# A change to a kernel

A Trainium2 kernel in Tile for eight cores. Each change is traced through the code before it is run; then its result is given, and at the end why.

## The inputs

From the reference program:

~~~python
kernel_name = 'mk_adj_resnorm_d4_adj_r2_878009'
~~~

The reference program's inputs, by name, type and shape, before any split over the cores:

~~~text
x: bfloat16 [64, 128, 256]
adj: bfloat16 [64, 128, 128]
nodemask: bfloat16 [64, 128]
L0_gnn_W1: bfloat16 [512, 256]
L0_gnn_b1: bfloat16 [512]
L0_gnn_gamma: bfloat16 [512]
L0_gnn_beta: bfloat16 [512]
L0_gnn_W2: bfloat16 [256, 512]
L0_gnn_b2: bfloat16 [256]
L1_gnn_W: bfloat16 [256, 256]
L1_gnn_a: bfloat16 [512, 1]
L2_gnn_W: bfloat16 [256, 256]
L2_gnn_b: bfloat16 [256]
L3_gnn_Wqk: bfloat16 [256, 512]
L3_gnn_Wv: bfloat16 [256, 256]
~~~

## The kernel

This version passes the check below.

~~~python
from contextlib import ExitStack
import concourse.bass as bass
from concourse import mybir
_R = ("core_a", "core_b", "hbm")
EPS = 1e-5
NEG = -9e15
def input_shard_spec():
    return {
        "x": (_R, None, None),
        "adj": (_R, None, None),
        "nodemask": (_R, None),
    }
def cV(n, rate=1, ps=0, ptr=0, acc=0):
    return ((62 if ps else 66) + 60 * ptr + n / rate) / 0.96 + 65 * acc
def cS(n, ps=0, ptr=0, acc=0):
    return ((61 if ps else 112) + n) / 1.2 + 93 * (ptr + acc)
def cP(n):
    return 140 + 1.9 * n
def cT(cols, k):
    return cols * 0.6 + 8 * k
class PS:
    def __init__(self, shape, dt):
        self.shape, self.dt, self.t = shape, dt, None
    def __getitem__(self, i):
        return self.t[i]
class Op:
    __slots__ = ("alts", "r", "w", "deps", "succ", "bl", "npred", "t0", "t1", "eng", "fn", "ready", "bias", "idx", "need", "cand", "cost")
class Plan:
    def __init__(self):
        self.ops, self.wr, self.rd, self.bias = [], {}, {}, 0.0
        self.users = {}
    def op(self, r, w, **alts):
        o = Op()
        o.alts = list(alts.items())
        o.r, o.w = [self._k(k) for k in r], [self._k(k) for k in w]
        o.deps, o.succ, o.bias, o.idx = set(), [], self.bias, len(self.ops)
        for t, s in o.r:
            for q, s2 in self.wr.get(id(t), ()):
                if s is None or s2 is None or s == s2:
                    o.deps.add(q)
            self.rd.setdefault(id(t), []).append((o, s))
        for t, s in o.w:
            for q, s2 in self.wr.get(id(t), []) + self.rd.get(id(t), []):
                if q is not o and (s is None or s2 is None or s == s2):
                    o.deps.add(q)
            self.wr.setdefault(id(t), []).append((o, s))
        for t in {id(t): t for t, _ in o.r + o.w}.values():
            if isinstance(t, PS):
                self.users.setdefault(id(t), []).append(o)
        self.ops.append(o)
        return o
    @staticmethod
    def _k(k):
        return k if isinstance(k, tuple) else (k, None)
    LAT = {"T": 260, "V": 140, "S": 140, "P": 140, "D": 2500}
    PRICE = {"V": 0.8, "S": 0.4, "P": 0.1}
    def link(self):
        for o in self.ops:
            for d in o.deps:
                d.succ.append(o)
            o.need = [t for t in {id(t): t for t, _ in o.r + o.w}.values() if isinstance(t, PS)]
            m = min(a[1][0] for a in o.alts)
            o.cand = [(e, c, fn, 0.0 if len(o.alts) == 1 else 0.5 * (c - m) + self.PRICE[e] * c) for e, (c, fn) in o.alts]
        for o in reversed(self.ops):
            c = min(a[1][0] for a in o.alts)
            o.bl = c + max((s.bl + self.LAT.get(o.alts[0][0], 0) for s in o.succ), default=0.0)
    def run(self, stagger, slot, alloc=None, nbanks=8):
        LAT = self.LAT
        free = {}
        bank_free, busy = [0.0] * nbanks, [False] * nbanks
        bank_of, left = {}, {k: len(v) for k, v in self.users.items()}
        for o in self.ops:
            o.npred, o.ready = len(o.deps), 0.0
        avail = [o for o in self.ops if not o.npred]
        end = 0.0
        while avail:
            best = None
            fb = sorted(bank_free[i] for i in range(nbanks) if not busy[i])
            for o in avail:
                base = o.ready
                n = sum(id(t) not in bank_of for t in o.need)
                if n:
                    if len(fb) < n:
                        continue
                    base = max(base, fb[n - 1])
                pr = stagger * o.bias - o.bl
                for e, c, fn, pen in o.cand:
                    s = max(base, free.get(e, 0.0))
                    key = ((s + pen) // slot, pr, o.idx)
                    if best is None or key < best[0]:
                        best = (key, o, e, c, fn, s)
            assert best is not None, "no PSUM bank"
            _, o, e, c, fn, s = best
            for t in o.need:
                if id(t) not in bank_of:
                    i = min((i for i in range(nbanks) if not busy[i]), key=lambda i: bank_free[i])
                    busy[i] = True
                    bank_of[id(t)] = i
                    if alloc:
                        t.t = alloc(t.shape, t.dt, i)
            t1 = s + c
            free[e] = t1
            o.eng, o.cost = e, c
            end = max(end, t1)
            if alloc:
                fn()
            avail.remove(o)
            lat = LAT.get(e, 0)
            for q in o.succ:
                q.npred -= 1
                q.ready = max(q.ready, t1 + lat)
                if not q.npred:
                    avail.append(q)
            for t in o.need:
                left[id(t)] -= 1
                if not left[id(t)]:
                    i = bank_of[id(t)]
                    busy[i] = False
                    bank_free[i] = t1 + lat
        return end
def kernel(tc, ins, outs):
    nc = tc.nc
    f32, bf = mybir.dt.float32, mybir.dt.bfloat16
    A = mybir.AluOpType
    F = mybir.ActivationFunctionType
    X = mybir.AxisListType.X
    V, S, P, T = nc.vector, nc.scalar, nc.gpsimd, nc.tensor
    out = outs[0]
    NG, G = 8, 2
    NB = NG // G
    N = G * 128
    pl = Plan()
    op = pl.op
    with ExitStack() as st:
        sb = st.enter_context(tc.tile_pool(name="sb", bufs=1))
        pp = st.enter_context(tc.tile_pool(name="pp", bufs=1, space=bass.MemoryType.PSUM))
        def tl(shape, dt, name):
            return sb.tile(shape, dt, name=name, tag=name)
        def ps(shape, dt=f32):
            return PS(shape, dt)
        def alloc(shape, dt, i):
            return pp.tile(shape, dt, name=f"ps{i}", tag=f"ps{i}")
        adj0 = tl([128, G, 128], bf, "adj0")
        adjr = tl([128, NG - G, 128], bf, "adjr")
        x0 = tl([128, G, 256], bf, "x0")
        xr = tl([128, NG - G, 256], bf, "xr")
        w1n = tl([128, 4, 256], bf, "w1n")
        w2n = tl([128, 2, 512], bf, "w2n")
        small = tl([24, 128], bf, "small")
        b2B = tl([128, 256], bf, "b2B")
        bgB = tl([128, 256], bf, "bgB")
        wg1 = tl([128, 2, 256], bf, "wg1")
        wg2 = tl([128, 2, 256], bf, "wg2")
        wqk = tl([128, 2, 512], bf, "wqk")
        wv = tl([128, 2, 256], bf, "wv")
        def load(eng, t0, dst, src, key=None):
            q = {nc.sync: "D", nc.scalar: "S", P: "P"}[eng]
            eng.dma_start(out=dst, in_=src)
            return t0
        def ready(key, t):
            o = op([], [key], D0=(t, lambda: None))
            return o
        def arrives(t, *tiles):
            for x_ in tiles:
                o = op([], [x_], **{f"L{len(pl.ops)}": (t, lambda: None)})
        idf = tl([128, 128], f32, "idf")
        P.memset(idf[:], 0.0)
        P.affine_select(out=idf[:], in_=idf[:], compare_op=A.not_equal, fill=1.0, base=0,
                        pattern=[[-1, 128]], channel_multiplier=1)
        warm = tl([128, 1], f32, "warm")
        V.memset(warm[:], 0.0)
        S.activation(out=warm[:], in_=warm[:], func=F.Exp)
        nc.sync.dma_start(out=adj0[:], in_=ins["adj"][0:G].rearrange("g n m -> n g m"))
        nc.scalar.dma_start(out=small[0:4, :], in_=ins["L0_gnn_b1"].rearrange("(c p) -> c p", p=128))
        nc.scalar.dma_start(out=small[4:12, :], in_=ins["nodemask"][:, :])
        nc.sync.dma_start(out=x0[:], in_=ins["x"][0:G].rearrange("g n d -> n g d"))
        P.dma_start(out=small[12:16, :], in_=ins["L0_gnn_gamma"].rearrange("(c p) -> c p", p=128))
        P.dma_start(out=small[16:20, :], in_=ins["L0_gnn_beta"].rearrange("(c p) -> c p", p=128))
        nc.scalar.dma_start(out=small[20:24, :], in_=ins["L1_gnn_a"].rearrange("(c p) o -> c (p o)", p=128))
        nc.sync.dma_start(out=w1n[:], in_=ins["L0_gnn_W1"].rearrange("(c p) d -> p c d", p=128))
        P.dma_start(out=b2B[:], in_=ins["L0_gnn_b2"][:].partition_broadcast(128))
        nc.sync.dma_start(out=adjr[:], in_=ins["adj"][G:NG].rearrange("g n m -> n g m"))
        nc.scalar.dma_start(out=w2n[:], in_=ins["L0_gnn_W2"].rearrange("(c p) d -> p c d", p=128))
        nc.sync.dma_start(out=xr[:], in_=ins["x"][G:NG].rearrange("g n d -> n g d"))
        nc.sync.dma_start(out=wg1[:], in_=ins["L1_gnn_W"].rearrange("(c p) d -> p c d", p=128))
        nc.sync.dma_start(out=wg2[:], in_=ins["L2_gnn_W"].rearrange("(c p) d -> p c d", p=128))
        P.dma_start(out=bgB[:], in_=ins["L2_gnn_b"][:].partition_broadcast(128))
        nc.sync.dma_start(out=wqk[:], in_=ins["L3_gnn_Wqk"].rearrange("(c p) d -> p c d", p=128))
        nc.sync.dma_start(out=wv[:], in_=ins["L3_gnn_Wv"].rearrange("(c p) d -> p c d", p=128))
        arrives(1800, adj0)
        arrives(3000, small, x0)
        arrives(4000, w1n, b2B)
        arrives(5000, w2n)
        arrives(5500, adjr)
        arrives(6500, xr)
        arrives(7000, wg1)
        arrives(8000, wg2, bgB)
        arrives(9000, wqk, wv)
        idb = tl([128, 128], bf, "idb")
        id2 = tl([128, 128], bf, "id2")
        ones = tl([128, 128], bf, "ones")
        nhalf = tl([128, 8], f32, "nhalf")
        cn = tl([128, 1], bf, "cn")
        V.memset(cn[:], -1.0 / 256)
        cm = tl([128, 2, 256], bf, "cm")
        V.tensor_copy(out=idb[:], in_=idf[:])
        V.memset(ones[:], 1.0)
        P.memset(nhalf[:], -0.5)
        V.tensor_scalar(out=id2[:], in0=idf[:], scalar1=2.0, scalar2=None, op0=A.mult)
        P.memset(cm[:], -1.0 / 256)
        for k in range(2):
            V.tensor_scalar(out=cm[:, k, k * 128:(k + 1) * 128], in0=idf[:], scalar1=1.0 / 256, scalar2=None, op0=A.subtract)
        arrives(1000, idf, idb, id2, ones, nhalf, cn)
        arrives(2500, cm)
        smT = tl([128, 24], f32, "smT")
        p = ps([128, 24], bf)
        op([small, idb], [p], T=(60, lambda p=p: T.transpose(p[:], small[:], idb[:24, :24])))
        op([p], [smT], V=(cV(24, 1, 1), lambda p=p: V.tensor_copy(out=smT[:], in_=p[:])))
        B1, MK, GA, BE, AA = 0, 4, 12, 16, 20
        def col(i, n):
            return smT[:, i:i + n]
        def bc(ap, n):
            return ap.unsqueeze(2).to_broadcast([128, ap.shape[1], n])
        def adj_g(b, g):
            return adj0[:, g, :] if b == 0 else adjr[:, (b - 1) * G + g, :]
        def adj_b(b):
            return adj0[:] if b == 0 else adjr[:, (b - 1) * G:b * G, :]
        def x_g(b, g):
            return x0[:, g, :] if b == 0 else xr[:, (b - 1) * G + g, :]
        def x_b(b):
            return x0[:] if b == 0 else xr[:, (b - 1) * G:b * G, :]
        def evac(dst, dkey, src, skey, n, rate=1, r=()):
            op([skey, *r], [dkey], S=(cS(n, 1), lambda: S.copy(out=dst(), in_=src())),
               V=(cV(n, rate, 1), lambda: V.tensor_copy(out=dst(), in_=src())))
        def scaled(dst, src, dkey, pairs, n, r=()):
            dt_, st_, sc_ = dst, src, pairs
            def onP():
                P.tensor_tensor(out=dt_(), in0=st_(), in1=bc(sc_(), n), op=A.mult)
            def onV():
                for g in range(G):
                    V.tensor_scalar(out=dt_()[:, g, :], in0=st_()[:, g, :], scalar1=sc_()[:, g:g + 1], scalar2=None, op0=A.mult)
            op(list(r), [dkey], P=(cP(G * n), onP), V=(G * cV(n, 4, 0, 1), onV))
        idg = idb[:].unsqueeze(1).to_broadcast([128, G, 128])
        AD = [dict() for _ in range(NB)]
        D = [dict() for _ in range(NB)]
        W = {}
        def adj_prep(b):
            src = adj0 if b == 0 else adjr
            pT = ps([128, G, 128], bf)
            def f():
                for g in range(G):
                    T.transpose(pT[:, g, :], adj_g(b, g), idb[:])
            op([src, idb], [pT], T=(cT(N, G), f))
            adjT = tl([128, G, 128], bf, f"adjT{b}")
            HT = tl([128, G, 128], bf, f"HT{b}")
            H = tl([128, G, 128], bf, f"H{b}")
            op([pT], [HT], V=(cV(N, 2, 1), lambda: V.tensor_scalar(out=HT[:], in0=pT[:], scalar1=0.0, scalar2=None, op0=A.not_equal)))
            evac(lambda: adjT[:], adjT, lambda: pT[:], pT, N, 2)
            op([src], [H], V=(cV(N, 4), lambda: V.tensor_scalar(out=H[:], in0=adj_b(b), scalar1=0.0, scalar2=None, op0=A.not_equal)))
            pc = ps([128, 2, G])
            def f():
                for g in range(G):
                    T.matmul(pc[:, 0, g:g + 1], H[:, g, :], ones[:, 0:1], start=True, stop=True)
                    T.matmul(pc[:, 1, g:g + 1], HT[:, g, :], adjT[:, g, 0:1], start=True, stop=True)
            op([H, HT, adjT, ones], [pc], T=(2 * G * 40, f))
            mx = tl([128, 2, G], f32, f"mx{b}")
            rc = tl([128, 2, G], f32, f"rc{b}")
            Dn = tl([128, G], f32, f"Dn{b}")
            op([pc], [mx], V=(cV(4, 1, 1), lambda: V.tensor_scalar(out=mx[:], in0=pc[:], scalar1=1.2e-38, scalar2=None, op0=A.max)))
            op([mx], [rc], V=(cV(16), lambda: V.reciprocal(out=rc[:], in_=mx[:])))
            op([pc, rc], [Dn], V=(cV(4, 1, 1), lambda: V.scalar_tensor_tensor(
                out=Dn[:], in0=pc[:, 1, :], scalar=0.0, in1=rc[:, 1, :], op0=A.is_gt, op1=A.mult)))
            HBT = tl([128, G, 128], bf, f"HBT{b}")
            HD = tl([128, G, 128], bf, f"HD{b}")
            scaled(lambda: HBT[:], lambda: HT[:], HBT, lambda: rc[:, 0, :], 128, [HT, rc])
            scaled(lambda: HD[:], lambda: H[:], HD, lambda: Dn[:], 128, [H, Dn])
            pH = ps([128, G, 128], bf)
            def f():
                for g in range(G):
                    T.transpose(pH[:, g, :], HD[:, g, :], idb[:])
            op([HD, idb], [pH], T=(cT(N, G), f))
            HDT = tl([128, G, 128], bf, f"HDT{b}")
            evac(lambda: HDT[:], HDT, lambda: pH[:], pH, N, 2)
            pP = ps([128, G, 128])
            def f():
                for g in range(G):
                    T.matmul(pP[:, g, :], HBT[:, g, :], HDT[:, g, :], start=True, stop=True)
            op([HBT, HDT], [pP], T=(cT(N, G), f))
            PT = tl([128, G, 128], bf, f"PT{b}")
            evac(lambda: PT[:], PT, lambda: pP[:], pP, N)
            AD[b].update(adjT=adjT, HT=HT, PT=PT)
        def adj_prep2(b):
            d = AD[b]
            adjT, HT = d["adjT"], d["HT"]
            nm = tl([128, G, 128], bf, f"nm{b}")
            AT = tl([128, G, 128], bf, f"AT{b}")
            op([adjT], [nm], V=(cV(N, 4), lambda: V.tensor_scalar(out=nm[:], in0=adjT[:], scalar1=0.5, scalar2=NEG, op0=A.is_le, op1=A.mult)))
            op([HT, idb], [AT], V=(cV(N, 2), lambda: V.tensor_tensor(out=AT[:], in0=HT[:], in1=idg, op=A.max)))
            pd = ps([128, G])
            def f():
                for g in range(G):
                    T.matmul(pd[:, g:g + 1], AT[:, g, :], ones[:, 0:1], start=True, stop=True)
            op([AT, ones], [pd], T=(80, f))
            deg = tl([128, G], f32, f"deg{b}")
            dinv = tl([128, G], f32, f"dinv{b}")
            sqd = tl([128, G], f32, f"sqd{b}")
            evac(lambda: deg[:], deg, lambda: pd[:], pd, G)
            op([deg, nhalf], [dinv], P=(700, lambda: P.tensor_tensor(out=dinv[:], in0=deg[:], in1=nhalf[:, 0:G], op=A.pow)))
            op([deg, dinv], [sqd], V=(cV(G), lambda: V.tensor_tensor(out=sqd[:], in0=deg[:], in1=dinv[:], op=A.mult)))
            ATd = tl([128, G, 128], bf, f"ATd{b}")
            dS = tl([128, G, 128], bf, f"dS{b}")
            aM = tl([128, G, 128], bf, f"aM{b}")
            scaled(lambda: ATd[:], lambda: AT[:], ATd, lambda: dinv[:], 128, [AT, dinv])
            def onP():
                P.tensor_tensor(out=dS[:], in0=idg, in1=bc(sqd[:], 128), op=A.mult)
            def onV():
                for g in range(G):
                    V.tensor_scalar(out=dS[:, g, :], in0=idb[:], scalar1=sqd[:, g:g + 1], scalar2=None, op0=A.mult)
            op([idb, sqd], [dS], P=(cP(N), onP), V=(G * cV(128, 4, 0, 1), onV))
            scaled(lambda: aM[:], lambda: adjT[:], aM, lambda: col(MK + b * G, G), 128, [adjT, smT])
            d.update(nm=nm, dinv=dinv, ATd=ATd, dS=dS, aM=aM)
        def prep_L0a():
            w1T = tl([128, 2, 512], bf, "w1T")
            for k in range(2):
                p = ps([128, 512], bf)
                def f(p=p, k=k):
                    for c in range(4):
                        T.transpose(p[:, c * 128:(c + 1) * 128], w1n[:, c, k * 128:(k + 1) * 128], idb[:])
                op([w1n, idb], [p], T=(cT(512, 4), f))
                evac(lambda k=k: w1T[:, k, :], (w1T, k), lambda p=p: p[:], p, 512, 2)
            W["w1T"] = w1T
        def prep_L0b():
            w2T = tl([128, 4, 256], bf, "w2T")
            for h in range(2):
                p = ps([128, 2, 256], bf)
                def f(p=p, h=h):
                    for i in range(2):
                        for k in range(2):
                            T.transpose(p[:, i, k * 128:(k + 1) * 128], w2n[:, k, (2 * h + i) * 128:(2 * h + i + 1) * 128], idb[:])
                op([w2n, idb], [p], T=(cT(512, 4), f))
                evac(lambda h=h: w2T[:, 2 * h:2 * h + 2, :], (w2T, h), lambda p=p: p[:], p, 512, 2)
            gr = tl([128, 8, 128], bf, "gr")
            onesg = ones[:].unsqueeze(1).to_broadcast([128, 4, 128])
            def f():
                P.tensor_tensor(out=gr[:, 0:4, :], in0=onesg, in1=bc(col(GA, 4), 128), op=A.mult)
                P.tensor_tensor(out=gr[:, 4:8, :], in0=onesg, in1=bc(col(BE, 4), 128), op=A.mult)
            def f2():
                for c in range(8):
                    V.tensor_scalar(out=gr[:, c, :], in0=ones[:], scalar1=col(GA + c, 1), scalar2=None, op0=A.mult)
            op([smT, ones], [gr], P=(2 * cP(512), f), V=(8 * cV(128, 4, 0, 1), f2))
            pm = ps([128, 2, 256])
            def f():
                for j in range(2):
                    for c in range(4):
                        T.matmul(pm[:, j, :], gr[:, 4 * j + c, :], w2T[:, c, :], start=(c == 0), stop=(c == 3))
            op([gr, w2T], [pm], T=(cT(2048, 8), f))
            w2x = tl([128, 4, 264], bf, "w2x")
            bwB = tl([128, 256], bf, "bwB")
            wm = tl([128, 256], f32, "wm")
            op([pm], [wm], S=(cS(256, 1), lambda: S.mul(out=wm[:], in_=pm[:, 0, :], mul=1.0 / 512)))
            op([pm], [bwB], S=(cS(256, 1), lambda: S.copy(out=bwB[:], in_=pm[:, 1, :])))
            op([], [(w2x, "m")], P=(200, lambda: P.memset(w2x[:, :, 256:264], 1.0 / 512)))
            for c in range(4):
                op([w2T, smT, wm], [(w2x, c)], V=(cV(256, 1, 0, 1), lambda c=c: V.scalar_tensor_tensor(
                    out=w2x[:, c, 0:256], in0=w2T[:, c, :], scalar=col(GA + c, 1), in1=wm[:], op0=A.mult, op1=A.subtract)))
            b2h = tl([128, 256], bf, "b2h")
            op([b2B], [b2h], V=(cV(256, 4), lambda: V.tensor_scalar(out=b2h[:], in0=b2B[:], scalar1=0.5, scalar2=None, op0=A.mult)))
            W.update(w2x=w2x, bwB=bwB, b2h=b2h)
        def prep_L1():
            p = ps([128, 2, 256], bf)
            def f(p=p):
                for o_ in range(2):
                    for k in range(2):
                        T.transpose(p[:, o_, k * 128:(k + 1) * 128], wg1[:, k, o_ * 128:(o_ + 1) * 128], idb[:])
            op([wg1, idb], [p], T=(cT(512, 4), f))
            wgT = tl([128, 2, 256], bf, "wgT")
            evac(lambda: wgT[:], wgT, lambda p=p: p[:], p, 512, 2)
            ar = tl([128, 4, 128], bf, "ar")
            onesg = ones[:].unsqueeze(1).to_broadcast([128, 4, 128])
            op([smT, ones], [ar], P=(cP(512), lambda: P.tensor_tensor(out=ar[:], in0=onesg, in1=bc(col(AA, 4), 128), op=A.mult)))
            p2 = ps([128, 2, 2, 128])
            def f():
                for k in range(2):
                    for j in range(2):
                        for o_ in range(2):
                            T.matmul(p2[:, k, j, :], wgT[:, o_, k * 128:(k + 1) * 128], ar[:, 2 * j + o_, :], start=(o_ == 0), stop=(o_ == 1))
            op([wgT, ar], [p2], T=(cT(1024, 8), f))
            war = tl([128, 2, 2, 128], bf, "war")
            evac(lambda: war[:], war, lambda: p2[:], p2, 512)
            W["war"] = war
        def prep_L3():
            wqT = tl([128, 4, 256], bf, "wqT")
            for h in range(2):
                p = ps([128, 2, 256])
                def f(p=p, h=h):
                    for i in range(2):
                        c = 2 * h + i
                        for k in range(2):
                            T.matmul(p[:, i, :], wqk[:, k, c * 128:(c + 1) * 128], cm[:, k, :], start=(k == 0), stop=(k == 1))
                op([wqk, cm], [p], T=(cT(1024, 4), f))
                evac(lambda h=h: wqT[:, 2 * h:2 * h + 2, :], (wqT, h), lambda p=p: p[:], p, 512)
            pm = ps([128, 2, 256])
            def f():
                for k in range(2):
                    for c in range(2):
                        T.matmul(pm[:, k, :], wqT[:, c, k * 128:(k + 1) * 128], wqT[:, 2 + c, :], start=(c == 0), stop=(c == 1))
            op([wqT], [pm], T=(cT(1024, 4), f))
            M = tl([128, 2, 256], bf, "M")
            op([pm], [M], S=(cS(512, 1), lambda: S.mul(out=M[:], in_=pm[:], mul=1.0 / 16)),
               V=(cV(512, 1, 1), lambda: V.tensor_scalar(out=M[:], in0=pm[:], scalar1=1.0 / 16, scalar2=None, op0=A.mult)))
            pt = ps([128, 2, 256])
            def f():
                for o_ in range(2):
                    for k in range(2):
                        T.matmul(pt[:, o_, :], wv[:, k, o_ * 128:(o_ + 1) * 128], cm[:, k, :], start=(k == 0), stop=(k == 1))
            op([cm, wv], [pt], T=(cT(1024, 4), f))
            wvT = tl([128, 2, 256], bf, "wvT")
            evac(lambda: wvT[:], wvT, lambda: pt[:], pt, 512)
            pv = ps([128, 2, 256])
            def f():
                for k in range(2):
                    for o_ in range(2):
                        T.matmul(pv[:, k, :], wvT[:, o_, k * 128:(k + 1) * 128], cm[:, o_, :], start=(o_ == 0), stop=(o_ == 1))
            op([cm, wvT], [pv], T=(cT(1024, 4), f))
            wvc = tl([128, 2, 256], bf, "wvc")
            evac(lambda: wvc[:], wvc, lambda: pv[:], pv, 512)
            W.update(M=M, wvc=wvc)
        def ln_stats(b, tag, src, skey, psum):
            stt = tl([128, G, 6], f32, f"st_{tag}{b}")
            mv = tl([128, G, 2], f32, f"mv_{tag}{b}")
            for g in range(G):
                op([skey(g)], [(stt, g)], V=(cV(256, 1, psum), lambda g=g: V.bn_stats(out=stt[:, g, :], in_=src(g))))
            for g in range(G):
                op([(stt, g)], [(mv, g)], V=(75, lambda g=g: V.bn_aggr(out=mv[:, g, :], in_=stt[:, g, :])))
            return mv
        def rstd_of(b, tag, var, key):
            r = tl([128, G], f32, f"r_{tag}{b}")
            ve = tl([128, G], f32, f"ve_{tag}{b}")
            def f():
                P.tensor_scalar(out=ve[:], in0=var(), scalar1=EPS, scalar2=None, op0=A.add)
                P.tensor_tensor(out=r[:], in0=ve[:], in1=nhalf[:, 0:G], op=A.pow)
            op([key, nhalf], [r], P=(900, f))
            return r
        def transposed(b, tag, x):
            p = ps([128, 2, G, 128], bf)
            for g in range(G):
                def f(g=g):
                    for k in range(2):
                        T.transpose(p[:, k, g, :], x[:, g, k * 128:(k + 1) * 128], idb[:])
                op([(x, g), idb], [(p, g)], T=(cT(256, 2), f))
            xT = tl([128, 2, N], bf, f"xT_{tag}{b}")
            evac(lambda: xT[:], xT, lambda: p[:].rearrange("p k g n -> p k (g n)"), p, 2 * N, 2)
            return xT
        def L0(b):
            d, ad = D[b], AD[b]
            PT = ad["PT"]
            xk = x0 if b == 0 else xr
            b2h, w1T, w2x, bwB = W["b2h"], W["w1T"], W["w2x"], W["bwB"]
            xb = tl([128, G, 256], bf, f"xb{b}")
            b2g = b2h[:].unsqueeze(1).to_broadcast([128, G, 256])
            op([xk, b2h], [xb], P=(cP(512), lambda: P.tensor_tensor(out=xb[:], in0=x_b(b), in1=b2g, op=A.add)),
               V=(cV(512, 2), lambda: V.tensor_tensor(out=xb[:], in0=x_b(b), in1=b2g, op=A.add)))
            p1 = ps([128, 2, G, 128])
            def f():
                for k in range(2):
                    for g in range(G):
                        T.matmul(p1[:, k, g, :], x_g(b, g)[:, k * 128:(k + 1) * 128], PT[:, g, :], start=True, stop=True)
            op([xk, PT], [p1], T=(cT(512, 4), f))
            t1 = tl([128, 2, N], bf, f"t1{b}")
            evac(lambda: t1[:], t1, lambda: p1[:].rearrange("p k g n -> p k (g n)"), p1, 512)
            rT = tl([128, 4, N], bf, f"rT{b}")
            for h in range(2):
                p = ps([128, 2, N])
                for i in range(2):
                    c = 2 * h + i
                    def f(p=p, c=c, i=i):
                        for k in range(2):
                            T.matmul(p[:, i, :], w1T[:, k, c * 128:(c + 1) * 128], t1[:, k, :], start=(k == 0), stop=(k == 1))
                    op([w1T, t1], [(p, i)], T=(cT(2 * N, 2), f))
                for i in range(2):
                    c = 2 * h + i
                    op([(p, i), smT], [(rT, c)],
                       S=(cS(N, 1, 1), lambda p=p, c=c, i=i: S.activation(out=rT[:, c, :], in_=p[:, i, :], func=F.Relu, bias=col(B1 + c, 1))),
                       V=(cV(N, 1, 1, 1), lambda p=p, c=c, i=i: V.tensor_scalar(
                           out=rT[:, c, :], in0=p[:, i, :], scalar1=col(B1 + c, 1), scalar2=0.0, op0=A.add, op1=A.max)))
            hv = tl([128, G], f32, f"hv{b}")
            e2 = tl([128, G], f32, f"e2{b}")
            junk = tl([128, G, 128], bf, f"gj{b}")
            qs = []
            for g in range(G):
                p = ps([128, 512])
                def f(p=p, g=g):
                    for c in range(4):
                        T.matmul(p[:, 264:392], rT[:, c, g * 128:(g + 1) * 128], rT[:, c, g * 128:(g + 1) * 128],
                                 start=(c == 0), stop=(c == 3))
                    for c in range(4):
                        T.matmul(p[:, 0:257], rT[:, c, g * 128:(g + 1) * 128], w2x[:, c, 0:257], start=(c == 0), stop=(c == 3))
                op([rT, w2x], [p], T=(cT(4 * 385, 8), f))
                op([p, idf], [(e2, g), (junk, g)], V=(cV(128, 1, 1, 0, 1), lambda p=p, g=g: V.scalar_tensor_tensor(
                    out=junk[:, g, :], in0=p[:, 264:392], scalar=1.0 / 512, in1=idf[:], op0=A.mult, op1=A.mult,
                    accum_out=e2[:, g:g + 1])))
                op([p, (e2, g)], [(hv, g)], V=(130, lambda p=p, g=g: V.scalar_tensor_tensor(
                    out=hv[:, g:g + 1], in0=p[:, 256:257], scalar=p[:, 256:257], in1=e2[:, g:g + 1],
                    op0=A.mult, op1=A.subtract, reverse1=True)))
                qs.append(p)
            rh = rstd_of(b, "h", lambda: hv[:], hv)
            v = tl([128, G, 256], bf, f"v0{b}")
            for g in range(G):
                op([qs[g], rh], [(v, g)],
                   S=(cS(256, 1, 1), lambda g=g: S.activation(out=v[:, g, :], in_=qs[g][:, 0:256], func=F.Copy, scale=rh[:, g:g + 1])),
                   V=(cV(256, 1, 1, 1), lambda g=g: V.tensor_scalar(
                       out=v[:, g, :], in0=qs[g][:, 0:256], scalar1=rh[:, g:g + 1], scalar2=None, op0=A.mult)))
            y = ps([128, G, 256])
            for g in range(G):
                def f(g=g):
                    T.matmul(y[:, g, :], PT[:, g, :], bwB[:], start=True, stop=False)
                    T.matmul(y[:, g, :], id2[:], xb[:, g, :], start=False, stop=False)
                    T.matmul(y[:, g, :], PT[:, g, :], v[:, g, :], start=False, stop=True)
                op([PT, bwB, xb, id2, (v, g)], [(y, g)], T=(cT(768, 3), f))
            mv = ln_stats(b, "l0", lambda g: y[:, g, :], lambda g: (y, g), 1)
            r = rstd_of(b, "l0", lambda: mv[:, :, 1], mv)
            nmr = tl([128, G], f32, f"nmr{b}")
            op([mv, r], [nmr], V=(cV(G), lambda: V.scalar_tensor_tensor(out=nmr[:], in0=mv[:, :, 0], scalar=-1.0, in1=r[:], op0=A.mult, op1=A.mult)))
            x1 = tl([128, G, 256], bf, f"x1{b}")
            for g in range(G):
                op([(y, g), mv, r, nmr], [(x1, g)],
                   S=(cS(256, 1, 2), lambda g=g: S.activation(
                       out=x1[:, g, :], in_=y[:, g, :], func=F.Identity, scale=r[:, g:g + 1], bias=nmr[:, g:g + 1])),
                   V=(cV(256, 1, 1, 2), lambda g=g: V.tensor_scalar(
                       out=x1[:, g, :], in0=y[:, g, :], scalar1=mv[:, g, 0:1], scalar2=r[:, g:g + 1], op0=A.subtract, op1=A.mult)))
            d["x1"] = x1
        def L1(b):
            d, ad = D[b], AD[b]
            x1, war, nm = d["x1"], W["war"], ad["nm"]
            xT = transposed(b, "1", x1)
            p = ps([128, G, 128])
            def f():
                pf = p[:].rearrange("p a b -> p (a b)")
                for k in range(2):
                    T.matmul(pf, war[:, k, 0, :], xT[:, k, :], start=(k == 0), stop=False)
                T.matmul(pf, idb[:], nm[:].rearrange("p a b -> p (a b)"), start=False, stop=False)
                for g in range(G):
                    for k in range(2):
                        T.matmul(p[:, g, :], xT[:, k, g * 128:(g + 1) * 128], war[:, k, 1, :], start=False,
                                 stop=(g == G - 1 and k == 1))
            op([war, xT, nm, idb], [p], T=(cT(3 * N + 4 * 128, 7), f))
            sc = tl([128, G, 128], f32, f"sc{b}")
            op([p], [sc], S=(cS(N, 1), lambda: S.copy(out=sc[:], in_=p[:])))
            mxn = tl([128, G], f32, f"mxn{b}")
            op([p], [mxn], V=(cV(N, 1, 1), lambda: V.tensor_reduce(out=mxn[:], in_=p[:], axis=X, op=A.max, negate=True)))
            nmx = tl([128, G], f32, f"nmx{b}")
            op([mxn], [nmx], V=(cV(G), lambda: V.scalar_tensor_tensor(
                out=nmx[:], in0=mxn[:], scalar=0.2, in1=mxn[:], op0=A.mult, op1=A.min)))
            e = tl([128, G, 128], f32, f"e{b}")
            op([sc], [e], V=(cV(N), lambda: V.scalar_tensor_tensor(out=e[:], in0=sc[:], scalar=0.2, in1=sc[:], op0=A.mult, op1=A.max)))
            at = tl([128, G, 128], bf, f"at{b}")
            sm = tl([128, G], f32, f"sm{b}")
            for g in range(G):
                op([e, nmx], [(at, g), (sm, g)], S=(cS(128, 0, 1, 1), lambda g=g: S.activation(
                    out=at[:, g, :], in_=e[:, g, :], func=F.Exp, bias=nmx[:, g:g + 1], accum_out=sm[:, g:g + 1])))
            rs = tl([128, G], f32, f"rs{b}")
            op([sm], [rs], V=(cV(16), lambda: V.reciprocal(out=rs[:], in_=sm[:])))
            wh = tl([128, G, 256], bf, f"wh{b}")
            pw = ps([128, G, 256])
            def f():
                for g in range(G):
                    for k in range(2):
                        T.matmul(pw[:, g, :], xT[:, k, g * 128:(g + 1) * 128], wg1[:, k, :], start=(k == 0), stop=(k == 1))
            op([xT, wg1], [pw], T=(cT(4 * 256, 4), f))
            for g in range(G):
                op([pw, rs], [(wh, g)],
                   S=(cS(256, 1, 1), lambda g=g: S.activation(out=wh[:, g, :], in_=pw[:, g, :], func=F.Copy, scale=rs[:, g:g + 1])),
                   V=(cV(256, 1, 1, 1), lambda g=g: V.tensor_scalar(
                       out=wh[:, g, :], in0=pw[:, g, :], scalar1=rs[:, g:g + 1], scalar2=None, op0=A.mult)))
            ph = ps([128, G, 256])
            for g in range(G):
                op([(at, g), (wh, g)], [(ph, g)], T=(cT(256, 1), lambda g=g: T.matmul(ph[:, g, :], at[:, g, :], wh[:, g, :], start=True, stop=True)))
            ex = tl([128, G, 256], bf, f"ex{b}")
            mn = tl([128, G, 256], bf, f"mn{b}")
            em = tl([128, G, 256], bf, f"em{b}")
            t = tl([128, G, 256], bf, f"t1r{b}")
            op([ph], [ex], S=(cS(512, 1), lambda: S.activation(out=ex[:], in_=ph[:], func=F.Exp)))
            op([ex], [mn], V=(cV(512, 4), lambda: V.tensor_scalar(out=mn[:], in0=ex[:], scalar1=1.0, scalar2=-1.0, op0=A.min, op1=A.add)))
            op([mn, x1], [em], V=(cV(512, 2), lambda: V.tensor_tensor(out=em[:], in0=mn[:], in1=x1[:], op=A.add)),
               P=(cP(512), lambda: P.tensor_tensor(out=em[:], in0=mn[:], in1=x1[:], op=A.add)))
            op([ph, em], [t], V=(cV(512, 1, 1), lambda: V.scalar_tensor_tensor(
                out=t[:], in0=ph[:], scalar=0.0, in1=em[:], op0=A.max, op1=A.add)))
            mv = ln_stats(b, "l1", lambda g: t[:, g, :], lambda g: t, 0)
            r = rstd_of(b, "l1", lambda: mv[:, :, 1], mv)
            x2 = tl([128, G, 256], bf, f"x2{b}")
            for g in range(G):
                op([t, mv, r], [(x2, g)], V=(cV(256, 4, 0, 2), lambda g=g: V.tensor_scalar(
                    out=x2[:, g, :], in0=t[:, g, :], scalar1=mv[:, g, 0:1], scalar2=r[:, g:g + 1], op0=A.subtract, op1=A.mult)))
            d["x2"] = x2
        def L2(b):
            d, ad = D[b], AD[b]
            x2, ATd, dS, dinv = d["x2"], ad["ATd"], ad["dS"], ad["dinv"]
            p2 = ps([128, 2, G, 128])
            for g in range(G):
                def f(g=g):
                    for k in range(2):
                        T.matmul(p2[:, k, g, :], x2[:, g, k * 128:(k + 1) * 128], ATd[:, g, :], start=True, stop=True)
                op([(x2, g), ATd], [(p2, g)], T=(cT(256, 2), f))
            t2 = tl([128, 2, N], bf, f"t2{b}")
            evac(lambda: t2[:], t2, lambda: p2[:].rearrange("p k g n -> p k (g n)"), p2, 512)
            pa = ps([128, G, 256])
            th = tl([128, G, 256], bf, f"th{b}")
            t3 = tl([128, G, 256], bf, f"t3{b}")
            for g in range(G):
                def f(g=g):
                    T.matmul(pa[:, g, :], dS[:, g, :], bgB[:], start=True, stop=False)
                    for k in range(2):
                        T.matmul(pa[:, g, :], t2[:, k, g * 128:(g + 1) * 128], wg2[:, k, :], start=False, stop=(k == 1))
                op([dS, bgB, t2, wg2], [(pa, g)], T=(cT(768, 3), f))
            for g in range(G):
                op([(pa, g), dinv], [(th, g)], S=(cS(256, 1, 1), lambda g=g: S.activation(
                    out=th[:, g, :], in_=pa[:, g, :], func=F.Tanh, scale=dinv[:, g:g + 1])))
            op([th, x2], [t3], V=(cV(512, 2), lambda: V.tensor_tensor(out=t3[:], in0=th[:], in1=x2[:], op=A.add)),
               P=(cP(512), lambda: P.tensor_tensor(out=t3[:], in0=th[:], in1=x2[:], op=A.add)))
            d.update(t3=t3)
        oT = [tl([128, G, 256], bf, f"o{b}") for b in range(NB)]
        OUT = object()
        every = [tl([128, 8, G, 256], bf, f"every{b}") for b in range(NB)]
        ov = out[:, :, :].rearrange("(r b g) n f -> b n r g f", r=8, b=NB)
        def L3(b):
            d, ad = D[b], AD[b]
            t3, aM = d["t3"], ad["aM"]
            M, wvc = W["M"], W["wvc"]
            rb = tl([128, G], bf, f"rb{b}")
            rm = tl([128, G], f32, f"rm{b}")
            ve = tl([128, G], f32, f"ve{b}")
            xT = transposed(b, "3", t3)
            pm = ps([128, G])
            def f():
                for g in range(G):
                    for k in range(2):
                        T.matmul(pm[:, g:g + 1], xT[:, k, g * 128:(g + 1) * 128], cn[:, 0:1], start=(k == 0), stop=(k == 1))
            op([xT, cn], [pm], T=(4 * 40, f))
            nm3 = tl([128, G], f32, f"nm3{b}")
            evac(lambda: nm3[:], nm3, lambda: pm[:], pm, G)
            vs3 = tl([128, G], f32, f"vs3{b}")
            r3 = tl([128, G], f32, f"r3{b}")
            v3 = tl([128, G], f32, f"v3{b}")
            sq = tl([128, G, 256], bf, f"sq{b}")
            for g in range(G):
                op([t3, nm3], [(sq, g), (vs3, g)], S=(cS(256, 0, 1, 1), lambda g=g: S.activation(
                    out=sq[:, g, :], in_=t3[:, g, :], func=F.Square, bias=nm3[:, g:g + 1], accum_out=vs3[:, g:g + 1])))
            def f():
                P.tensor_scalar(out=v3[:], in0=vs3[:], scalar1=1.0 / 256, scalar2=EPS, op0=A.mult, op1=A.add)
                P.tensor_tensor(out=r3[:], in0=v3[:], in1=nhalf[:, 0:G], op=A.pow)
            op([vs3, nhalf], [r3, v3], P=(900, f))
            op([r3], [rb], V=(cV(G), lambda: V.tensor_copy(out=rb[:], in_=r3[:])), P=(150, lambda: P.tensor_copy(out=rb[:], in_=r3[:])))
            op([r3, smT], [rm], P=(160, lambda: P.tensor_tensor(out=rm[:], in0=r3[:], in1=col(MK + b * G, G), op=A.mult)))
            op([v3], [ve], P=(160, lambda: P.tensor_scalar(out=ve[:], in0=v3[:], scalar1=EPS, scalar2=None, op0=A.mult)))
            pq = ps([128, 2, N])
            def f():
                for k in range(2):
                    for j in range(2):
                        T.matmul(pq[:, k, :], M[:, j, k * 128:(k + 1) * 128], xT[:, j, :], start=(j == 0), stop=(j == 1))
            op([M, xT], [pq], T=(cT(4 * N, 4), f))
            qT = tl([128, 2, N], bf, f"qT{b}")
            evac(lambda: qT[:], qT, lambda: pq[:], pq, 512)
            pg = ps([128, G, 128])
            def f():
                for g in range(G):
                    for k in range(2):
                        T.matmul(pg[:, g, :], xT[:, k, g * 128:(g + 1) * 128], qT[:, k, g * 128:(g + 1) * 128],
                                 start=(k == 0), stop=(k == 1))
            op([xT, qT], [pg], T=(cT(512, 4), f))
            pr = tl([128, G, 128], bf, f"pr{b}")
            op([pg, aM], [pr], V=(cV(N, 1, 1), lambda: V.tensor_tensor(out=pr[:], in0=pg[:], in1=aM[:], op=A.mult)))
            pw = ps([128, G])
            def f():
                for g in range(G):
                    T.matmul(pw[:, g:g + 1], pr[:, g, :], rb[:, g:g + 1], start=True, stop=True)
            op([pr, rb], [pw], T=(80, f))
            w = tl([128, G], f32, f"w{b}")
            op([pw, rm], [w], V=(cV(G, 1, 1), lambda: V.tensor_tensor(out=w[:], in0=pw[:], in1=rm[:], op=A.mult)))
            pt = ps([G, 128])
            op([w, idf], [pt], T=(350, lambda: T.transpose(pt[:], w[:], idf[:])))
            mxn = tl([G, 1], f32, f"wmx{b}")
            op([pt], [mxn], V=(cV(128, 1, 1), lambda: V.tensor_reduce(out=mxn[:], in_=pt[:], axis=X, op=A.max, negate=True)))
            we = tl([G, 128], f32, f"we{b}")
            ws = tl([G, 1], f32, f"ws{b}")
            op([pt, mxn], [we, ws], S=(cS(128, 1, 1, 1), lambda: S.activation(out=we[:], in_=pt[:], func=F.Exp, bias=mxn[:], accum_out=ws[:])))
            wr = tl([G, 1], f32, f"wr{b}")
            op([ws], [wr], V=(cV(16), lambda: V.reciprocal(out=wr[:], in_=ws[:])))
            wn = tl([G, 128], f32, f"wn{b}")
            op([we, wr], [wn], V=(cV(128, 2, 0, 1), lambda: V.tensor_scalar(out=wn[:], in0=we[:], scalar1=wr[:], scalar2=None, op0=A.mult)))
            pa = ps([128, G])
            op([wn, idf], [pa], T=(250, lambda: T.transpose(pa[:], wn[:], idf[:G, :G])))
            al = tl([128, G], f32, f"al{b}")
            evac(lambda: al[:], al, lambda: pa[:], pa, G)
            u = tl([128, G, 256], bf, f"u{b}")
            pv = ps([128, G, 256])
            def f():
                for g in range(G):
                    for k in range(2):
                        T.matmul(pv[:, g, :], xT[:, k, g * 128:(g + 1) * 128], wvc[:, k, :], start=(k == 0), stop=(k == 1))
            op([xT, wvc, wn], [pv], T=(cT(1024, 4), f))
            for g in range(G):
                op([pv, al, t3], [(u, g)], V=(cV(256, 1, 1, 1), lambda g=g: V.scalar_tensor_tensor(
                    out=u[:, g, :], in0=pv[:, g, :], scalar=al[:, g:g + 1], in1=t3[:, g, :], op0=A.mult, op1=A.add)))
            vsu = tl([128, G], f32, f"vsu{b}")
            for g in range(G):
                op([(u, g), nm3], [(sq, g), (vsu, g)], S=(cS(256, 0, 1, 1), lambda g=g: S.activation(
                    out=sq[:, g, :], in_=u[:, g, :], func=F.Square, bias=nm3[:, g:g + 1], accum_out=vsu[:, g:g + 1])))
            vf = tl([128, G], f32, f"vf{b}")
            r = tl([128, G], f32, f"rf{b}")
            op([ve, vsu], [vf], V=(cV(G), lambda: V.scalar_tensor_tensor(
                out=vf[:], in0=vsu[:], scalar=1.0 / 256, in1=ve[:], op0=A.mult, op1=A.add)))
            op([vf, nhalf], [r], P=(700, lambda: P.tensor_tensor(out=r[:], in0=vf[:], in1=nhalf[:, 0:G], op=A.pow)))
            o = oT[b]
            for g in range(G):
                op([(u, g), nm3, r], [(o, g)], V=(cV(256, 4, 0, 2), lambda g=g: V.tensor_scalar(
                    out=o[:, g, :], in0=u[:, g, :], scalar1=nm3[:, g:g + 1], scalar2=r[:, g:g + 1], op0=A.add, op1=A.mult)))
            def send():
                inc = cc.remote_dma_broadcast_einops(every[b][:], o[:], remote_sem=cc.sems[b], repeat="R p g f -> S p R g f")
                cc.wait_inc(cc.sems[b], inc, acquire=[every[b][:]])
            op([o], [every[b]], P=(3000, send))
            for g in range(G):
                op([every[b]], [(ov, b, g)[0:2] if False else (OUT, (b, g))], D=(1600, lambda: None))
        with tc.collective(replica_groups=[list(range(8))], shared_outs=[e[:] for e in every], sems=NB) as cc:
            adj_prep(0)
            prep_L0a()
            prep_L0b()
            L0(0)
            adj_prep2(0)
            prep_L1()
            L1(0)
            L2(0)
            prep_L3()
            L3(0)
            for b in range(1, NB):
                pl.bias = float(b)
                adj_prep(b)
                L0(b)
                adj_prep2(b)
                L1(b)
                L2(b)
                L3(b)
            pl.link()
            best = min((pl.run(sg, sl), sg, sl) for sg in (0.0, 3000.0, 6000.0, 9000.0, 12000.0) for sl in (1.0, 100.0, 250.0))
            with tc.manual_schedule():
                pl.run(best[1], best[2], alloc)
            print(best, {e: round(sum(o.cost for o in pl.ops if o.eng == e)) for e in "TVSPD"})
        for b in range(NB):
            for g in range(G):
                (nc.sync, nc.scalar)[g % 2].dma_start(out=ov[b][:, :, g, :], in_=every[b][:, :, g, :])
~~~

## The check

Each version is built for the chip and then run in the instruction-level simulator with its race detector on. The run must end, and the outputs must be finite and agree with the reference within bounds. A version can fail by a data race, a semaphore race, a deadlock, NaN or inf, wrong values, a read of memory that it has not written, or a refusal by the build. The simulator fills memory that was never written with NaN and refuses most reads of bytes that still belong to an earlier tile. Tile gives a tile its slot at its first write; tiles of one tag take their slots in the order in which the code first writes them, while other ready work may be reordered; a deadlock over slots is found when the kernel is built. The race detector takes semaphore waits and drains, with what follows from them, as order. Queue order serves between TensorE's matmuls and transposes, except in the row-tile case below; on another engine it does not order a compute instruction's write after an earlier compute instruction's read, whatever the distance. It also counts as data races, when nothing orders them, two engines on one PSUM bank and 32-partition quadrant, reads included; two matmuls from different row tiles of one tiling mode into one bank and quadrant; and two Pool instructions in which different Q7 cores both read or both write the same 16 partitions, the cores being counted from each operand's start partition. A wait on an engine's compute instruction covers its earlier compute instructions. Most reads of SBUF or PSUM bytes last written under another tensor's name are refused, padding included.

## Change 1, to the kernel above

~~~diff
--- before.py
+++ after.py
@@ -1,6 +1,7 @@
 from contextlib import ExitStack
 import concourse.bass as bass
 from concourse import mybir
+from concourse.libnrt import PhysicalAddress, get_dma_mask_from_physical, logical_to_physical_core_id
 _R = ("core_a", "core_b", "hbm")
 EPS = 1e-5
 NEG = -9e15
@@ -620,7 +621,7 @@
             d.update(t3=t3)
         oT = [tl([128, G, 256], bf, f"o{b}") for b in range(NB)]
         OUT = object()
-        every = [tl([128, 8, G, 256], bf, f"every{b}") for b in range(NB)]
+        every = [tl([128, 7, G, 256], bf, f"every{b}") for b in range(NB)]
         ov = out[:, :, :].rearrange("(r b g) n f -> b n r g f", r=8, b=NB)
         def L3(b):
             d, ad = D[b], AD[b]
@@ -715,11 +716,37 @@
                 op([(u, g), nm3, r], [(o, g)], V=(cV(256, 4, 0, 2), lambda g=g: V.tensor_scalar(
                     out=o[:, g, :], in0=u[:, g, :], scalar1=nm3[:, g:g + 1], scalar2=r[:, g:g + 1], op0=A.add, op1=A.mult)))
             def send():
-                inc = cc.remote_dma_broadcast_einops(every[b][:], o[:], remote_sem=cc.sems[b], repeat="R p g f -> S p R g f")
-                cc.wait_inc(cc.sems[b], inc, acquire=[every[b][:]])
-            op([o], [every[b]], P=(3000, send))
-            for g in range(G):
-                op([every[b]], [(ov, b, g)[0:2] if False else (OUT, (b, g))], D=(1600, lambda: None))
+                total = 0
+                for arm in tc.SwitchCoreId([mybir.EngineType.Pool, mybir.EngineType.SP]):
+                    rank = arm.logical % 8
+                    root = arm.logical - rank
+                    if rank:
+                        dst, mask = route(arm, rank)
+                        cc.remote_dma(every[b][:, rank - 1], o[:], remote_sem=cc.sems[b], pid=dst.pnc, routing_id=dst.rid,
+                                      dma_engine_mask=mask)
+                    else:
+                        cc.wait_entry_barrier(synchronizes=[every[b][:]])
+                        total = sum(bin(route(arm, r)[1]).count("1") for r in range(1, 8))
+                        cc.wait_inc(cc.sems[b], total, acquire=[every[b][:]])
+                        store_own()
+                        for g in range(G):
+                            store(g)
+            def store(g):
+                nc.sync.dma_start(out=ov[b][:, 1:8, g, :], in_=every[b][:, :, g, :])
+            def store_own():
+                nc.sync.dma_start(out=ov[b][:, 0, :, :], in_=o[:])
+            arr = object()
+            op([o], [(OUT, (b, "own"))], D=(200, lambda: None))
+            op([o], [arr], P=(300, send))
+            op([arr], [every[b]], **{f"L{b}": (1500, lambda: None)})
+            for g in range(G):
+                op([every[b]], [(OUT, (b, g))], D=(1400, lambda: None))
+        def route(arm, r):
+            root = arm.logical - arm.logical % 8
+            node = arm.node_id_4
+            src = logical_to_physical_core_id(root + r, node)
+            dst = logical_to_physical_core_id(root, node)
+            return PhysicalAddress.from_phys(dst), get_dma_mask_from_physical(src, dst)
         with tc.collective(replica_groups=[list(range(8))], shared_outs=[e[:] for e in every], sems=NB) as cc:
             adj_prep(0)
             prep_L0a()
@@ -744,6 +771,3 @@
             with tc.manual_schedule():
                 pl.run(best[1], best[2], alloc)
             print(best, {e: round(sum(o.cost for o in pl.ops if o.eng == e)) for e in "TVSPD"})
-        for b in range(NB):
-            for g in range(G):
-                (nc.sync, nc.scalar)[g % 2].dma_start(out=ov[b][:, :, g, :], in_=every[b][:, :, g, :])
~~~

### Trace

1. Hunks in order.
   - Import: `PhysicalAddress`, `get_dma_mask_from_physical`, `logical_to_physical_core_id`.
   - `every[b]` goes from `[128, 8, G, 256]` to `[128, 7, G, 256]`, tags `every0` to `every3`, pool `sb`, bufs 1.
   - `send` becomes a switch on the core's identity over Pool and SP. Ranks 1 to 7 call `cc.remote_dma` into slot `rank - 1`; rank 0 waits on `cc.sems[b]` and stores to `out`.
   - The planner ops after `send` are replaced: an `own` op on D, `arr` on P, an `L{b}` op, two D ops. `route` is new.
   - The final loop storing `every[b]` to `out` on the sync and scalar queues is removed.

2. Space. Each `every[b]` shrinks from 8·2·256·2 = 8192 bytes per partition to 7168, four times. SBUF use falls; no PSUM tile is added. Closed.

3. Slots. Rank 1 writes `every[b][:, 0]`, rank 4 writes `every[b][:, 3]`, rank 7 writes `every[b][:, 6]`. All seven slots have exactly one writer, and rank 0 has no slot. The source `o[:]` is `[128, 2, 256]`, as is the slot. `store(g)` reads `every[b][:, :, g, :]`, shape `[128, 7, 256]`, into `ov[b][:, 1:8, g, :]`, also `[128, 7, 256]`. Slot `rank - 1` goes to row `rank`, so rank 1 lands in r = 1 and rank 7 in r = 7. `store_own` puts `[128, 2, 256]` into `ov[b][:, 0, :, :]`. For each b all eight r and both g are written once. No index is out of bounds and no DRAM bytes are written twice.

4. Operands. The stores are plain copies issued from SP; `every` and `o` are bf16, and the removed loop copied bf16 `every` to the same `out` on the same kind of queue, so no new cast appears. Partition stays dim 0 of each SBUF side. The remote source is SBUF, not PSUM. No operand rule is broken.

5. Names. `send` uses `route`, defined in `kernel` after `L3`; the lambdas run only in `pl.run(best[1], best[2], alloc)`, after `route` exists. `store` and `store_own` are locals of the same `L3(b)` call, bound before the run. The generator's `r` has its own scope, so it does not overwrite `L3`'s tile `r`. `b` and `o` are per-call locals, so all four sends keep their own. `root` in `send` is unused. Closed.

6. Planner. The keys `(OUT, (b, "own"))` and `arr` are plain objects, not `PS`, so no bank is claimed. The op `f"L{b}"` has one alternative, so `PRICE[e]` is never evaluated for "L0"; `LAT.get` gives 0. "L0" to "L3" are also names made by `arrives`, but they only share a modelled time in `free`. `fn()` for these is `lambda: None`. The printed sum over "TVSPD" skips L. `send` depends on `[o]`, and both halves `(o, 0)` and `(o, 1)` match the whole-tile read, since `s is None`. So both VectorE writers of `o` are traced before `send`. No deadlock arises in the plan.

7. Does the semaphore count match? Rank 0 waits for `total = sum(bin(route(arm, r)[1]).count("1") for r in range(1, 8))`. The mask given by sender r is `route(arm, rank)[1]` with the same `root`, since `arm.logical - arm.logical % 8` is equal for the group, and the same `r`. If every engine in the mask posts one increment, the seven senders post exactly `total`. The Trainium skill says each participating engine's last descriptor is a strongly ordered +1, landing after that engine's data. For remote transfers the increment rule of `cc.remote_dma` is not printed, but the count follows that principle. Waiting for the full sum also means no subset of senders can meet it early.

8. Can two rounds mix on one semaphore? `sems=NB` gives four, and round b uses `cc.sems[b]` once. Round 1 from a fast sender cannot satisfy the wait of round 0. Closed by `remote_sem=cc.sems[b]`.

9. Can a sender write before rank 0 is ready? `every[b]` has its own tag, is never otherwise written locally, and is not reused. Rank 0 calls `cc.wait_entry_barrier(synchronizes=[every[b][:]])`; whether `cc.remote_dma` waits for the same barrier on the sender is inside the builder. No printed line shows an earlier local access to those bytes that an early arrival would disturb.

10. Is the read of `every[b]` ordered after arrival? `cc.wait_inc(..., acquire=[every[b][:]])` is on Pool; the stores follow on SP in the same arm. They read the acquired bytes, so Tile's dependency adds the Pool-to-SP wait, and SP is one of the switch's two engines. `store_own` reads `o`, written by VectorE, with a tracked dependency as well. On senders `o` is written only once per b, so the remote read meets no later write.

11. Do the cores deadlock? Ranks 1 to 7 wait for nothing from rank 0's data; they only send. Rank 0 waits for sends that depend on local compute. Pool on rank 0 stalls in round b while it waits, delaying its own `P` ops, but no sender needs those. SP holds only input loads before the first switch. There is no cycle.

12. Who writes `out` on ranks 1 to 7? The removed loop stored the full output on every core; now only the `else` arm stores. If each core's copy is compared, seven copies are unwritten and read as NaN. `route` sends everything deliberately to `root`, whose copy is complete. Which copies the comparison takes is not shown, nor is an output shard spec printed, so this stays open.

13. Numerics are unchanged: `o` is copied byte for byte as before.

14. Weighing. Indices, counts, ordering and planner close on printed lines. The riskiest new access is SP's read of `every[b]`, closed by `cc.wait_inc` with `acquire` over the full `total`. The remaining risk, ahead of the unseen mask semantics, is `out` on the other seven cores, which would show as NaN; no printed line requires those copies, and rank 0's is whole. The forecast is a pass, with that reservation.

Verdict before the run: it passes the check (chance of passing: 64 in 100).

### Result

The version passed the check.

## Why change 1 passed

A near version read memory that it had not written, or went out of bounds:

~~~text
concourse.bass_interp.WorkerFailure: Worker process crashed during simulation: 4 (exit code 1), 7 (exit code 1)
Worker 4 raised RuntimeError: Attempt to read data for sbuf tensor every0_157 (id: 32) accessed memory that's uninitialized
(The other workers' errors are in this exception's `raised`, and on stderr.)
~~~

From that version to this one:

~~~diff
--- before.py
+++ after.py
@@ -718,5 +718,5 @@
             def send():
                 total = 0
-                for arm in tc.SwitchCoreId([mybir.EngineType.Pool]):
+                for arm in tc.SwitchCoreId([mybir.EngineType.Pool, mybir.EngineType.SP]):
                     rank = arm.logical % 8
                     root = arm.logical - rank
@@ -729,4 +729,7 @@
                         total = sum(bin(route(arm, r)[1]).count("1") for r in range(1, 8))
                         cc.wait_inc(cc.sems[b], total, acquire=[every[b][:]])
+                        store_own()
+                        for g in range(G):
+                            store(g)
             def store(g):
                 nc.sync.dma_start(out=ov[b][:, 1:8, g, :], in_=every[b][:, :, g, :])
@@ -734,9 +737,9 @@
                 nc.sync.dma_start(out=ov[b][:, 0, :, :], in_=o[:])
             arr = object()
-            op([o], [(OUT, (b, "own"))], D=(200, store_own))
+            op([o], [(OUT, (b, "own"))], D=(200, lambda: None))
             op([o], [arr], P=(300, send))
             op([arr], [every[b]], **{f"L{b}": (1500, lambda: None)})
             for g in range(G):
-                op([every[b]], [(OUT, (b, g))], D=(1400, lambda g=g: store(g)))
+                op([every[b]], [(OUT, (b, g))], D=(1400, lambda: None))
         def route(arm, r):
             root = arm.logical - arm.logical % 8
~~~

The riskiest place is the read of `every[b]`. After change 1 only rank 0 receives: ranks 1 to 7 take the `cc.remote_dma` arm, and the printed code puts nothing into their own `every[b]`. A store from `every[b]` that runs on all cores therefore reads bytes never written on seven of them.

The near version did that. Its `store(g)` sat in the D op after the switch, `D=(1400, lambda g=g: store(g))`, outside any arm. A dependent after the join waits for the largest count that any arm announces, and the join pads the other arms up to that count, so nothing holds ranks 1 to 7 for data that never comes. The message matches: workers 4 and 7 crashed, and worker 4 read uninitialized `every0_157`. The reader is `store(g)` at b = 0, the only printed instruction that reads `every0`.

The passing version calls `store(g)` inside the `else` arm, with SP added to the switch. There `cc.wait_inc(cc.sems[b], total, acquire=[every[b][:]])` makes the SP reads wait for that arm's count. The removed loop could store `every[b]` on every core because the broadcast filled every core's buffer.

`total` sums the mask bits by the same `route` the senders use. The rule against unwritten reads comes from the check and the message; the meaning of `cc.wait_inc` and of the join is the tools' own and stands in no printed line.

On a chip. No chip run of this version is shown, and a pass in the simulator leaves that open.

The trace in hindsight. The forecast was right. Steps 10 and 12 decided it: the reads sit behind `acquire`, and "now only the `else` arm stores". But step 12 treats that as a danger to `out` and misses that it keeps seven cores from reading an unwritten `every[b]`.

Step 10 is false in "is on Pool" and "Pool-to-SP wait": without `block_collective=True` the call executes nothing, and the SP reads wait for the count directly. Step 11 is false in "Pool on rank 0 stalls in round b while it waits": the call holds no engine, and it is the stores on SP that wait for the count.

Steps 7 and 9 rested on unprinted behaviour of `cc.remote_dma`. The pass settles for the simulator that the count is met and that the comparison accepts `out` as stored by rank 0 alone.

To carry over. When a broadcast to all cores becomes a gather to one, check that every read of the receive buffer runs only in the receiving core's arm, because the other cores' copies are never written.
